# A change to a kernel

A Trainium2 kernel in raw Bass. Each change is traced through the code before it is run; then its result is given, and at the end why.

## The inputs

From the reference program:

~~~python
kernel_name = 'mk_audio_tower_d1_tok_audfeat512_r4_f529a3'
~~~

The reference program's inputs, by name, type and shape:

~~~text
x: float32 [8, 750, 23]
L0_tok_W: float32 [128, 115]
L0_tok_b: float32 [128]
L0_tok_gamma: float32 [128]
L0_tok_beta: float32 [128]
L0_attn_W_ih: float32 [256, 128]
L0_attn_W_hh: float32 [256, 256]
L0_attn_b_ih: float32 [256]
L0_attn_b_hh: float32 [256]
L0_attn_W_out: float32 [128, 256]
L0_attn_b_out: float32 [128]
L0_ffn_gate_w: float32 [4, 128]
L0_ffn_thr_w: float32 [1, 128]
L0_ffn_fc1_w: float32 [4, 128, 128]
L0_ffn_lora_A: float32 [4, 128, 16]
L0_ffn_lora_B: float32 [4, 16, 128]
L0_ffn_fc2_w: float32 [4, 128, 128]
~~~

## The kernel

This version passes the check below. Parts that the changes do not touch are left out, as marked.

~~~python
from contextlib import ExitStack
import concourse.bass as bass
from concourse import mybir
ALU = mybir.AluOpType
ACT = mybir.ActivationFunctionType
AX_X = mybir.AxisListType.X
F32 = mybir.dt.float32
F32R = mybir.dt.float32r
I32 = mybir.dt.int32
P = 128
EPS = 1e-5
def audio_tower(nc, x, tok_w, tok_b, tok_gamma, tok_beta, w_ih, w_hh, b_ih, b_hh, w_out, b_out,
                gate_w, thr_w, fc1_w, lora_a, lora_b, fc2_w, out):
    B, T, D = x.shape
    FEAT, PATCH = tok_w.shape
    CONTEXT = PATCH // D
    HID = w_hh.shape[0]
    KH = HID // P
    E, R = lora_a.shape[0], lora_a.shape[2]
    L = T - CONTEXT + 1
    CHUNKS = P // B
    G = 4
    STEPS = -(-L // (CHUNKS * G)) * G
    GROUPS = STEPS // G
    WARM = 20
    LAST = L - (CHUNKS - 1) * STEPS
    W = G * P
# ... lines 28 to 31 left out
    FIRST = GROUPS - WARM // G
    TOL = 2.0 ** -20
    assert KH == 2 and FEAT == P and E * ER == P and GROUPS % 2 == 0 and WARM % G == 0
    assert FULL % 2 == 0 and 0 < CUT < G and 2 * (WARM // G + 1) == GROUPS >= 6
    COLS = (CHUNKS - 1) * B
    with ExitStack() as ctx:
        def sb(name, shape, dt=F32):
            return ctx.enter_context(nc.sbuf_tensor(name, shape, dt))
# ... lines 40 to 45 left out
        wih_raw = sb("wih_raw", [P, KH, P])
        whh_raw = sb("whh_raw", [P, KH, HID])
# ... lines 48 to 50 left out
        gate_raw = sb("gate_raw", [ER, P])
        lorab_raw = sb("lorab_raw", [E * R, P])
        lora_a_sb = sb("lora_a_sb", [P, E, ER])
        tokw_t = sb("tokw_t", [PATCH, P])
        tok_bias = sb("tok_bias", [P, 1])
# ... lines 56 to 61 stand in the diff
        fc1_lo = sb("fc1_lo", [P, E * P], F32R)
        fc2_t = sb("fc2_t", [P, E * P])
        gate_t = sb("gate_t", [P, ER])
        lorab_t = sb("lorab_t", [P, E, ER])
        adapt = sb("adapt", [P, P])
        x_sb = sb("x_sb", [P, (STEPS + CONTEXT - 1) * D])
        x_piece = sb("x_piece", [P, 2, XW])
        patch_t = sb("patch_t", [PATCH, 2, W])
        y_sb = sb("y_sb", [P, GROUPS * W])
# ... lines 71 to 75 left out
        hb = sb("hb", [P, 2, W])
# ... lines 77 to 80 left out
        z_sb = sb("z_sb", [P, 2, W])
        h_tok = sb("h_tok", [P, GROUPS * W])
        a_in = sb("a_in", [P, GROUPS * W])
        state = sb("state", [P, KH, STEPS + 1, P])
        def h2_rows(g):
            return state[:, 0, bass.ds(G * g + 1, G), :]
        def z2_cols(g):
# ... lines 88 to 95 stand in the diff
        g_max = sb("g_max", [P, G])
        g_den = sb("g_den", [P, 2, G])
        g_inv = sb("g_inv", [P, 2, G])
        g_p = sb("g_p", [P, G, E])
        g_w = sb("g_w", [P, G, E])
# ... lines 101 to 105 left out
        w_feat = sb("w_feat", [P, W])
        hidden = sb("hidden", [P, 2, E, W])
        low = sb("low", [P, W])
        o_sb = sb("o_sb", [P, 2, W])
        diff = sb("diff", [P, KH, P])
        agree = sb("agree", [P, 1])
        cmp_col = sb("cmp_col", [P, 4])
        ok_f = sb("ok_f", [1, 1])
        ok_i = sb("ok_i", [1, 1], I32)
        bank = [ctx.enter_context(nc.psum_tensor(f"bank{i}", [P, W], F32)) for i in range(8)]
        names = """ident_zero ident_made x_landed x_landed2 tok_landed vec_landed rnn_landed fc1_landed ffn_landed
# ... lines 117 to 123 stand in the diff
            wf_ready fc1_done hidden_act hidden_dve low_done low_ready mix_done out_ready
            stored0 stored1 stored_cut"""
        S = {n: sem(n) for n in names.split()}
        def wait_past(eng, name, value):
            if not (isinstance(value, int) and value <= 0):
                eng.wait_ge(S[name], value)
        def wait_apart(eng, name, value):
            if not (isinstance(value, int) and value <= 0):
# ... lines 132 to 135 left out
        def group_of(u):
            return (u + FIRST) % GROUPS
        def one(j):
            return slice(j * P, (j + 1) * P)
        rb = [[bank[0], bank[1]], [bank[2], bank[3]]]
# ... lines 141 to 144 left out
        prep = [
            (0, [(tokw_raw[:, :], P, PATCH), (tokb_raw[:, :], 1, P)], [("tok_landed", 2)]),
            (0, [(wih_raw[:, m, :], P, P) for m in range(KH)] + [(vec_raw[:, :], 8, P)],
             [("rnn_landed", 2), ("vec_landed", 5)]),
            (3, [(fc1_raw[:, e, :], P, P) for e in range(E)], [("fc1_landed", 1)]),
            (1, [(whh_raw[:, m, k * P:(k + 1) * P], P, P) for m in range(KH) for k in range(KH)], []),
            (2, [(wout_raw[:, k * P:(k + 1) * P], P, P) for k in range(KH)]
             + [(gate_raw[:, :], ER, P), (lorab_raw[:, :], E * R, P)], [("ffn_landed", 6)]),
            (6, [(fc2_raw[:, e, :], P, P) for e in range(E)], []),
        ]
# ... lines 155 to 160 stand in the diff
            rows = STEPS + CONTEXT - 1
            early = (2 * G + CONTEXT - 1) * D
            def x_rows(a, b):
                sp.dma_start(x_sb[0:COLS, a:b], bass.AP(tensor=x.tensor, offset=a,
                             ap=[[STEPS * D, CHUNKS - 1], [T * D, B], [1, b - a]]))\
# ... lines 166 to 169 left out
            sp.dma_start(x_sb[COLS:P, 0:(LAST + CONTEXT - 1) * D],
                         bass.AP(tensor=x.tensor, offset=(CHUNKS - 1) * STEPS * D,
                                 ap=[[T * D, B], [1, (LAST + CONTEXT - 1) * D]])).then_inc(S["x_landed"], 16)
            x_rows(early, rows * D)
            sp.dma_start(wih_raw[:, :, :], w_ih.rearrange("(m h) i -> h m i", m=KH)).then_inc(S["rnn_landed"], 16)
            sp.dma_start(whh_raw[:, :, :], w_hh.rearrange("(m h) i -> h m i", m=KH)).then_inc(S["rnn_landed"], 16)
            sp.wait_ge(S["vec_zeroed"], 1)
            for r, v in ((4, b_ih), (6, b_hh)):
                sp.dma_start(vec_raw[r:r + 2, :], v.rearrange("(m h) -> m h", m=KH))\
# ... lines 179 to 189 left out
            def store(c0, n_chunks, g, half, steps, name):
                sp.dma_start(
                    bass.AP(tensor=out.tensor, offset=(c0 * STEPS + G * g) * P,
                            ap=[[STEPS * P, n_chunks], [L * P, B], [1, steps * P]]),
                    o_sb[c0 * B:(c0 + n_chunks) * B, half, 0:steps * P]).then_inc(S[name], 16)
            def store_all(n0):
                with sp.Fori(0, FULL // 2) as p:
# ... lines 197 to 205 left out
                with sp.Fori(FULL // 2 + 1, GROUPS // 2) as p:
# ... lines 207 to 218 left out
        def _(pool):
# ... lines 220 to 225 left out
            def piece(g, half):
                nc.gpsimd.tensor_copy(x_piece[:, half, :], x_sb[:, bass.ds(g * (G * D), XW)])\
# ... lines 228 to 231 left out
            with pool.Fori(1, GROUPS // 2) as p:
# ... lines 233 to 240 left out
            def inverse_std(half, ready, n, step, j0=0):
                wait_apart(pool, ready, n + 1)
                nc.gpsimd.tensor_scalar(ln_ve[:, half, j0:], ln_mv[:, half, j0:, 1], EPS, None, ALU.add)\
                    .then_inc(S[step], 1)
                pool.wait_ge(S[step], 2 * n + 1)
                nc.gpsimd.tensor_tensor(ln_rs[:, half, j0:], ln_ve[:, half, j0:], half_neg[:, j0:], ALU.pow)\
                    .then_inc(S[step], 1)
            pool.wait_ge(S["head_step"], HEAD_MOMENTS)
            nc.gpsimd.tensor_scalar(ln_ve[:, 0, 0:1], ln_mv[:, 0, 0:1, 1], EPS, None, ALU.add)\
                .then_inc(S["head_step"], 1)
            pool.wait_ge(S["head_step"], HEAD_VAR)
            nc.gpsimd.tensor_tensor(ln_rs[:, 0, 0:1], ln_ve[:, 0, 0:1], half_neg[:, 0:1], ALU.pow)\
# ... lines 253 to 267 stand in the diff
            for g in range(2, 5):
                z_copy(g, g % 2, g)
            inverse_std(0, "mv2_ready", GROUPS - 2, "ln2_step")
            z_copy(5, 1, 5)
            inverse_std(0, "mv2_ready", GROUPS - 1, "ln2_step")
            with pool.Fori(3, GROUPS // 2) as p:
# ... lines 274 to 277 left out
            with pool.If(ok == 0):
                with pool.Fori(0, GROUPS) as q:
                    inverse_std(0, "mv2_ready", GROUPS + q, "ln2_step")
                with pool.Fori(0, GROUPS // 2) as p:
# ... lines 282 to 285 left out
        def _(act):
            act.dma_start(tokb_raw[:, :], tok_b.rearrange("(a d) -> a d", a=1)).then_inc(S["tok_landed"], 16)
            def copied(dst, src):
                return nc.scalar.activation(dst, src, ACT.Copy)
# ... lines 290 to 292 left out
            with act.Fori(0, GROUPS // 2) as p:
                for half in range(2):
                    act.wait_ge(S["y_done"], 2 * p + half + 1)
                    nc.scalar.activation(y_sb[:, bass.ds((2 * p + half) * W, W)], bank[6 + half][:, :],
                                         ACT.Relu, bias=tok_bias[:, 0:1]).then_inc(S["y_ready"], 1)
            act.wait_ge(S["prep_done"], PREP_IH)
            copied(vecs[:, :], bank[0][:, KH * P:KH * P + 8])
            copied(wih_t[:, :], bank[0][:, 0:KH * P]).then_inc(S["prep_copied"], 1)
            act.wait_ge(S["prep_done"], PREP_FC1)
            copied(fc1_hi[:, :], bank[3][:, :]).then_inc(S["prep_copied"], 1)
            act.wait_ge(S["prep_done"], PREP_HH)
            copied(whh_t[:, :], bank[1][:, :]).then_inc(S["prep_copied"], 1)
            def bn_apply(u, half, j0=0, signal="hb_ready", j1=G):
                if not (isinstance(u, int) and u < 2):
                    act.wait_ge(S["h_done"], u - 1)
                nc.scalar.activation(hb[:, half, j0 * P:j1 * P],
                                     y_sb[:, bass.ds(group_of(u) * W + j0 * P, (j1 - j0) * P)], ACT.Identity,
                                     bias=bn_ab[:, 2:3], scale=bn_ab[:, 0:1]).then_inc(S[signal], 1)
            def keep_rows(u, half, j0=0):
                act.wait_ge(S["h_stats"], u + 1)
                copied(h_tok[:, bass.ds(group_of(u) * W + j0 * P, W - j0 * P)], h_bank[half][:, j0 * P:])\
                    .then_inc(S["h_kept"], 1)
            def keep_normed(u, half, j0=0):
                act.wait_ge(S["z_done"], u + 1)
                copied(a_in[:, bass.ds(group_of(u) * W + j0 * P, W - j0 * P)], z_bank[half][:, j0 * P:])\
                    .then_inc(S["a_ready"], 1)
            act.wait_ge(S["prep_done"], PREP_OUT)
            copied(wout_t[:, :], bank[2][:, 0:KH * P])
            copied(gate_t[:, :], bank[2][:, 2 * P:2 * P + ER])
            copied(lorab_t[:, :, 0:R], bank[2][:, 3 * P:3 * P + E * R].rearrange("p (e r) -> p e r", e=E))\
                .then_inc(S["prep_copied"], 1)
            act.wait_ge(S["prep_done"], PREP_FC2)
            copied(fc2_t[:, :], bank[6][:, :]).then_inc(S["prep_copied"], 1)
            act.wait_ge(S["bn_step"], 4)
            bn_apply(0, 0, signal="head_step", j1=1)
            bn_apply(0, 0, j0=1)
            act.wait_ge(S["prep_done"], len(prep) + 1)
            copied(adapt[:, :], h_bank[1][:, 0:P]).then_inc(S["adapt_done"], 1)
            bn_apply(1, 1)
            act.wait_ge(S["head_step"], HEAD_Z)
            head_cols = slice(FIRST * W, FIRST * W + P)
            copied(h_tok[:, head_cols], head_bank[:, 0:P]).then_inc(S["head_kept"], 1)
            keep_rows(0, 0, j0=1)
            act.wait_ge(S["head_step"], HEAD_BACK)
# ... lines 337 to 367 stand in the diff
                nc.scalar.activation(h_feat[:, :], wo_bank[:, :], ACT.Identity, bias=vecs[:, 2:3])\
                    .then_inc(S["hf_ready"], 1)
# ... lines 370 to 378 stand in the diff
                        if not first or g >= 3:
                            keep_z2(g - 3, g - 3)
                    if j == 2:
                        if first and g == 0:
                            keep_normed(GROUPS - 1, 1)
                        if not first or g >= 1:
# ... lines 385 to 395 stand in the diff
                copied(logit_f[:, :], gate_bank[:, 0:P]).then_inc(S["logit_ready"], 1)
            def unit(n, e, half):
                act.wait_ge(S["fc1_done"], E * n + e + 1)
                wait_past(act, "low_done", n - 1)
                nc.scalar.activation(hidden[:, half, e, :], fc_bank[e % 2][:, :], ACT.Relu)\
                    .then_inc(S["hidden_act"], 1)
            def spread_w(n):
                act.wait_ge(S["w_turned"], n + 1)
                wait_past(act, "low_ready", n)
                copied(w_feat[:, :], w_bank[:, :]).then_inc(S["wf_ready"], 1)
# ... lines 406 to 412 stand in the diff
            def widen_w(n):
                act.wait_ge(S["gate_step"], 10 * n + 10)
                wait_past(act, "w_turned", n)
                for j in range(G):
# ... lines 417 to 434 left out
            def experts(n0, hooks):
                logits(n0 + 1)
                for g in range(4):
                    group(g, n0 + g, g % 2, hook=hooks.get(g))
                with act.Fori(2, GROUPS // 2 - 1) as p:
                    for half in range(2):
# ... lines 441 to 451 stand in the diff
                        3: lambda: keep_z2(GROUPS - 1, GROUPS - 1)})
            act.wait_ge(S["ok_ready"], 1)
            ok = act.value_load(ok_i[0:1, 0:1], min_val=0, max_val=1)
            with act.If(ok == 0):
                with act.Fori(0, GROUPS) as q:
# ... lines 457 to 464 left out
        def _(dve):
# ... lines 466 to 471 left out
            for k in range(KH):
                nc.vector.memset(state[:, k, 0:2, :], 0.0).then_inc(S[f"state{k}"], 1)
# ... lines 474 to 478 left out
            def stats(g):
                wait_apart(dve, "y_ready", g + 1)
                nc.vector.bn_stats(bn_st[:, bass.ds(g, 1), :], y_sb[:, bass.ds(g * W, W)])\
                    .then_inc(S["bn_stats_done"], 1)
            def stats_short(g):
                wait_apart(dve, "y_ready", g + 1)
                nc.vector.bn_stats(bn_st[:, g, :], by_step(y_sb[:, g * W:(g + 1) * W])[:, :, 0:COLS])\
                    .then_inc(S["bn_stats_done"], 1)
            def stats_cut(g):
                dve.wait_ge(S["y_ready"], g + 1)
                nc.vector.bn_stats(bn_st[:, g, :], y_sb[:, g * W:g * W + CUT * P])
                nc.vector.bn_stats(bn_st[:, GROUPS, :], by_step(y_sb[:, g * W:(g + 1) * W])[:, CUT:G, 0:COLS])\
# ... lines 491 to 496 left out
            with dve.Fori(1, FULL // 2 + 1) as p:
# ... lines 498 to 507 left out
            nc.vector.tensor_tensor(bias_h[:, :], vecs[:, 4:6], vecs[:, 6:8], ALU.add)
            dve.wait_ge(S["prep_copied"], PREP_FC1)
            nc.vector.tensor_tensor(fc1_lo[:, :], bank[3][:, :], fc1_hi[:, :].bitcast(F32), ALU.subtract)\
# ... lines 511 to 516 left out
            nc.vector.tensor_tensor(bn_ab[:, 2:3], vecs[:, 1:2], bn_ab[:, 1:2], ALU.subtract)\
                .then_inc(S["bn_step"], 1)
            def ln1_stats(u, half, j0=0):
                wait_apart(dve, "h_done", u + 1)
                for j in range(j0, G):
                    last = nc.vector.bn_stats(ln_st[:, half, j, :], h_bank[half][:, one(j)])
                last.then_inc(S["h_stats"], 1)
            def ln1_moments(u, half, j0=0):
                wait_apart(dve, "h_stats", u + 1)
                for j in range(j0, G):
                    last = nc.vector.bn_aggr(ln_mv[:, half, j, :], ln_st[:, half, j, :])
                last.then_inc(S["ln_mv_ready"], 1)
            def ln1_norm(u, half, j0=0):
                dve.wait_ge(S["ln_step"], 2 * u + 2)
                dve.wait_ge(S["h_kept"], u + 1)
                wait_past(dve, "z_done", u - 1)
                for j in range(j0, G):
                    last = nc.vector.tensor_scalar(
# ... lines 535 to 543 stand in the diff
            dve.wait_ge(S["head_step"], HEAD_STATS)
            nc.vector.bn_aggr(ln_mv[:, 0, 0, :], ln_st[:, 0, 0, :]).then_inc(S["head_step"], 1)
            ln1_stats(0, 0, j0=1)
            ln1_moments(0, 0, j0=1)
            dve.wait_ge(S["head_step"], HEAD_RS)
            nc.vector.tensor_scalar(z_sb[:, 0, 0:P], head_bank[:, 0:P], ln_mv[:, 0, 0, 0:1], ln_rs[:, 0, 0:1],
                                    ALU.subtract, ALU.mult).then_inc(S["head_step"], 1)
# ... lines 551 to 573 stand in the diff
                                        ALU.add).then_inc(S["h2_ready"], 1)
            def h2_stats(q, n):
                wait_apart(dve, "h2_ready", n + 1)
                for j in range(G):
                    last = nc.vector.bn_stats(ln_st[:, 0, j, :], state[:, 0, bass.ds(G * q + j + 1, 1), :])
                last.then_inc(S["h2_stats"], 1)
            def h2_moments(n):
# ... lines 581 to 583 left out
                last.then_inc(S["mv2_ready"], 1)
            def h2_norm(q, n):
                dve.wait_ge(S["ln2_step"], 2 * n + 2)
                wait_past(dve, "z2_done", n)
                for j in range(G):
                    last = nc.vector.tensor_scalar(
# ... lines 590 to 599 stand in the diff
                        if j == 0:
                            h2_stats(g - 2, g - 2)
                        if j == 1:
                            h2_moments(g - 2)
                        if j == 2:
                            h2_norm(g - 2, g - 2)
                    if first and g == GROUPS - 1:
                        if j == 1:
                            split_z(0, 0, 0)
                        elif j == 2:
                            gates_a(0)
            def over_experts(v, n):
                return v.unsqueeze(2).to_broadcast([P, G, n])
            def gates_a(n):
# ... lines 614 to 618 left out
                nc.vector.tensor_tensor(g_in[:, :, 0:E], lg[:, :, 0:E], over_experts(g_max[:, :], E),
                                        ALU.subtract).then_inc(S["gate_step"], 1)
            def gates_b(n):
# ... lines 622 to 631 left out
                step(7, nc.vector.tensor_tensor(g_w[:, :, :], g_p[:, :, :],
                                                over_experts(g_inv[:, 1, :], E), ALU.subtract))
# ... lines 634 to 650 left out
            def add_up(g, n, half, earlier):
                dve.wait_ge(S["mix_done"], n + 1)
                wait_past(dve, f"stored{half}", 16 * earlier)
                nc.vector.tensor_tensor(by_step(o_sb[:, half, :]), by_step(mix_bank[:, :]), h2_rows(g), ALU.add)\
                    .then_inc(S["out_ready"], 1)
# ... lines 656 to 662 stand in the diff
                    gates_a(n + 1)
                if before:
                    weigh(n - 1)
                unit(n, 1, half)
                if a:
                    a()
                if more:
# ... lines 670 to 675 left out
            def experts(n0, hooks):
# ... lines 677 to 679 left out
                with dve.Fori(2, GROUPS // 2 - 1) as p:
                    for half in range(2):
                        group(2 * p + half, n0 + 2 * p + half, half, m0 + p)
                for half in range(2):
                    g = GROUPS - 2 + half
                    group(g, n0 + g, half, m0 + g // 2, more=(half == 0))
# ... lines 686 to 695 stand in the diff
                                    ALU.subtract).then_inc(S["diff_done"], 1)
            gates_b(0)
            dve.wait_ge(S["diff_turned"], 1)
            turned = cmp_bank[0:COLS, :].rearrange("p (a c) -> p a c", a=2)
            nc.vector.tensor_reduce(cmp_col[0:COLS, 0:2], turned, AX_X, ALU.max)
            nc.vector.tensor_reduce(cmp_col[0:COLS, 2:3], turned[:, 0, :], AX_X, ALU.min)\
                .then_inc(S["cmp_step"], 1)
            def agreement():
                dve.wait_ge(S["cmp_step"], 1)
                nc.vector.scalar_tensor_tensor(cmp_col[0:COLS, 3:4], cmp_col[0:COLS, 2:3], -1.0,
                                               cmp_col[0:COLS, 0:1], ALU.mult, ALU.max).then_inc(S["cmp_step"], 1)
                dve.wait_ge(S["cmp_step"], 2)
                nc.vector.scalar_tensor_tensor(agree[0:COLS, :], cmp_col[0:COLS, 1:2], TOL,
                                               cmp_col[0:COLS, 3:4], ALU.mult, ALU.is_ge).then_inc(S["cmp_step"], 1)
            def verdict():
                dve.wait_ge(S["cmp_turned"], 1)
                nc.vector.tensor_reduce(ok_f[:, :], cmp_bank[0:1, 0:COLS], AX_X, ALU.min)\
# ... lines 713 to 725 left out
            with dve.If(ok == 0):
                def redo_step(n, s, col):
                    dve.wait_ge(S["redo_pre"], n + 1)
                    for m in range(KH):
                        last = nc.vector.tensor_scalar(
                            state[:, m, bass.ds(s + 1, 1), bass.ds(col, B)], bank[m][:, 0:B],
                            bias_h[:, m:m + 1], 0.0, ALU.add, ALU.max)
                    last.then_inc(S["redo_state"], 1)
                dve.wait_ge(S["out_ready"], GROUPS)
                nc.vector.memset(state[:, :, 0, 0:B], 0.0).then_inc(S["redo_state"], 1)
                with dve.Fori(0, CHUNKS - 1) as c:
                    with dve.Fori(0, STEPS) as s:
                        redo_step(c * STEPS + s, s, c * B)
                    dve.wait_ge(S["redo_state"], (c + 1) * (STEPS + 1))
                    nc.vector.tensor_copy(state[:, :, 0, bass.ds(c * B + B, B)],
                                          state[:, :, STEPS, bass.ds(c * B, B)]).then_inc(S["redo_state"], 1)
                with dve.Fori(0, STEPS) as s:
                    redo_step((CHUNKS - 1) * STEPS + s, s, COLS)
                with dve.Fori(0, GROUPS) as q:
# ... lines 745 to 754 left out
        def _(pe):
            def turn(n):
# ... lines 757 to 759 left out
                for i, (src, rows, cols) in enumerate(sources):
                    last = nc.tensor.transpose(bank[b][0:cols, i * P:i * P + rows], src, ident[0:rows, 0:rows])
# ... lines 762 to 769 left out
            def patches(g, half):
                pe.wait_ge(S["piece_ready"], g + 1)
                wait_past(pe, "patch_copied", g - 1)
                for j in range(G):
                    last = nc.tensor.transpose(bank[4 + half][0:PATCH, one(j)],
# ... lines 775 to 789 left out
            with pe.Fori(2, GROUPS // 2) as p:
# ... lines 791 to 801 left out
            def ln1_turn(u, half, j0=0):
                pe.wait_ge(S["hb_ready"], u + 1)
                wait_past(pe, "h_kept", u - 1)
                for j in range(j0, G):
                    last = nc.tensor.transpose(h_bank[half][:, one(j)], hb[:, half, one(j)], ident[:, :])
                last.then_inc(S["h_done"], 1)
            def ln1_back(u, half, j0=0):
                pe.wait_ge(S["z_ready"], u + 1)
                wait_past(pe, "a_ready", u - 1)
                for j in range(j0, G):
                    last = nc.tensor.transpose(z_bank[half][:, one(j)], z_sb[:, half, one(j)], ident[:, :])
# ... lines 813 to 816 left out
            for e in range(E):
                last = nc.tensor.matmul(h_bank[1][ER * e:ER * (e + 1), 0:P], lorab_t[:, e, :],
                                        fc2_t[:, one(e)], start=True, stop=True)
# ... lines 820 to 822 left out
            nc.tensor.transpose(head_bank[:, 0:P], hb[:, 0, 0:P], ident[:, :]).then_inc(S["head_step"], 1)
            ln1_turn(0, 0, j0=1)
            pe.wait_ge(S["adapt_done"], 1)
            ln1_turn(1, 1)
# ... lines 827 to 876 stand in the diff
                mm = nc.tensor.matmul(wo_bank[:, :], wout_t[:, one(k)], state[:, k, bass.ds(G * q + 1, G), :],
                                      start=(k == 0), stop=(k == KH - 1))
                if k == KH - 1:
                    mm.then_inc(S["wout_done"], 1)
            def h2_turn(n):
                pe.wait_ge(S["hf_ready"], n + 1)
                wait_past(pe, "h2_ready", n)
                for j in range(G):
                    last = nc.tensor.transpose(h2_bank[:, one(j)], h_feat[:, one(j)], ident[:, :])
                last.then_inc(S["h2_done"], 1)
            def z2_turn(n):
                pe.wait_ge(S["z2_ready"], n + 1)
                wait_past(pe, "zf_ready", n)
# ... lines 890 to 901 stand in the diff
                        pe.wait_ge(S["a_ready"], GROUPS)
                    if j == 3 and (not first or g >= 2):
                        z2_turn(g - 2)
                    if not first or g >= 1:
                        if j < 2:
                            w_out(g - 1, j, g - 1)
                        elif j == 2:
                            h2_turn(g - 1)
                    if not more:
                        if j == 0:
                            gate(0, 0)
                        elif j == 1:
                            gate_turn(0)
                        elif j == 3:
                            gate(1, 1)
            def gate(n, half):
                pe.wait_ge(S["zc_ready"], n + 1)
                wait_past(pe, "gate_step", 10 * n - 7)
                for j in range(G):
                    last = nc.tensor.matmul(gate_bank[ER * j:ER * (j + 1), 0:P], gate_t[:, :],
                                            z_feat[:, half, one(j)], start=True, stop=True)
# ... lines 923 to 926 left out
            def fc1(n, e, half):
                if e == 3:
                    pe.wait_ge(S["hidden_dve"], n + 1)
                else:
                    wait_past(pe, "hidden_act", 3 * n + (-1, 0, 1)[e])
# ... lines 932 to 938 stand in the diff
            def low_rank(n, half):
                pe.wait_ge(S["hidden_act"], 3 * n + 3)
                pe.wait_ge(S["hidden_dve"], n + 1)
                wait_past(pe, "low_ready", n)
# ... lines 943 to 946 left out
            def w_turn(n):
                pe.wait_ge(S["w_ready"], n + 1)
                wait_past(pe, "wf_ready", n)
                for j in range(G):
                    last = nc.tensor.transpose(w_bank[:, one(j)], w_wide[:, j, :, :], ident[:, :])
                last.then_inc(S["w_turned"], 1)
            def mix(n):
                pe.wait_ge(S["low_ready"], n + 1)
                wait_past(pe, "out_ready", n)
                for j in range(G):
                    last = nc.tensor.matmul(mix_bank[:, one(j)], low[:, one(j)], adapt[:, :], start=True, stop=True)
# ... lines 958 to 976 left out
            def experts(n0, hooks):
                for g in range(4):
                    group(n0 + g, g % 2, before=(g > 0), **hooks.get(g, {}))
                with pe.Fori(2, GROUPS // 2 - 1) as p:
# ... lines 981 to 986 left out
            def compare():
                pe.wait_ge(S["diff_done"], 1)
                for k in range(KH):
                    nc.tensor.transpose(cmp_bank[0:COLS, one(k)], diff[:, k, 0:COLS], ident[:, :])
                    last = nc.tensor.transpose(cmp_bank[0:COLS, one(KH + k)], state[:, k, STEPS, 0:COLS],
                                               ident[:, :])
                last.then_inc(S["diff_turned"], 1)
            def finish_rnn():
                for k in range(KH):
                    w_out(GROUPS - 1, k, GROUPS - 1)
            def turn_agreement():
                pe.wait_ge(S["cmp_step"], 3)
                nc.tensor.transpose(cmp_bank[0:1, 0:COLS], agree[0:COLS, :], ident[0:COLS, 0:COLS])\
                    .then_inc(S["cmp_turned"], 1)
            def last_turn():
                pe.wait_ge(S["cmp_step"], 4)
# ... lines 1003 to 1012 stand in the diff
            experts(0, {0: {"a": finish_rnn, "b": turn_agreement},
                        1: {"b": last_turn},
                        2: {"b": lambda: z2_turn(GROUPS - 2)},
                        3: {"b": lambda: z2_turn(GROUPS - 1)}})
            pe.wait_ge(S["ok_ready"], 1)
            ok = pe.value_load(ok_i[0:1, 0:1], min_val=0, max_val=1)
            with pe.If(ok == 0):
                def redo_step(n, s, col):
                    pe.wait_ge(S["redo_state"], n)
                    for m in range(KH):
                        nc.tensor.matmul(bank[m][:, 0:B], wih_t[:, one(m)],
                                         a_in[:, bass.ds(s * P + col, B)], start=True, stop=False)
                        for k in range(KH):
                            last = nc.tensor.matmul(
                                bank[m][:, 0:B], whh_t[:, one(m * KH + k)],
                                state[:, k, bass.ds(s, 1), bass.ds(col, B)], start=False, stop=(k == KH - 1))
                    last.then_inc(S["redo_pre"], 1)
                with pe.Fori(0, CHUNKS - 1) as c:
                    with pe.Fori(0, STEPS) as s:
                        redo_step(c * (STEPS + 1) + s + 1, s, c * B)
                with pe.Fori(0, STEPS) as s:
                    redo_step((CHUNKS - 1) * (STEPS + 1) + s + 1, s, COLS)
                pe.wait_ge(S["redo_state"], CHUNKS * (STEPS + 1))
                pe.wait_ge(S["out_ready"], GROUPS)
                with pe.Fori(0, GROUPS) as q:
                    for k in range(KH):
# ... lines 1039 to 1049 left out
def kernel(**inputs):
# ... lines 1051 to 1060 left out
    B, T, D = inputs['x'].shape
    O, F = inputs['L0_tok_W'].shape
    out = nc.dram_tensor("out_dram", (B, T - F // D + 1, O), _mybir.dt.float32, kind="ExternalOutput").ap()
# ... lines 1064 to 1066 left out
~~~

## The check

Each version is built for the chip and then run in the instruction-level simulator with its race detector on. The run must end, and the outputs must be finite and agree with the reference within bounds. A version can fail by a data race, a semaphore race, a deadlock, NaN or inf, wrong values, a read of memory that it has not written, or a refusal by the build. The simulator fills memory that was never written with NaN and refuses most reads of bytes that still belong to an earlier tile. The race detector takes semaphore waits and drains, with what follows from them, as order. Queue order serves between TensorE's matmuls and transposes, except in the row-tile case below; on another engine it does not order a compute instruction's write after an earlier compute instruction's read, whatever the distance. It also counts as data races, when nothing orders them, two engines on one PSUM bank and 32-partition quadrant, reads included; two matmuls from different row tiles of one tiling mode into one bank and quadrant; and two Pool instructions in which different Q7 cores both read or both write the same 16 partitions, the cores being counted from each operand's start partition. A wait on an engine's compute instruction covers its earlier compute instructions. Most reads of SBUF or PSUM bytes last written under another tensor's name are refused, padding included.

## Change 1, to the kernel above

~~~diff
--- before.py
+++ after.py
@@ -56,6 +56,8 @@
         vecs = sb("vecs", [P, 8])
         bias_h = sb("bias_h", [P, KH])
         wih_t = sb("wih_t", [P, KH * P])
+        wih_hi = sb("wih_hi", [P, KH * P], F32R)
+        wih_lo = sb("wih_lo", [P, KH * P], F32R)
         whh_t = sb("whh_t", [P, KH * KH * P])
         wout_t = sb("wout_t", [P, KH * P])
         fc1_hi = sb("fc1_hi", [P, E * P], F32R)
@@ -88,8 +90,8 @@
             return y_sb[:, bass.ds(g * W, W)]
         h_feat = sb("h_feat", [P, W])
         z_feat = sb("z_feat", [P, 2, W])
-        z_hi = sb("z_hi", [P, 2, W], F32R)
-        z_lo = sb("z_lo", [P, 2, W], F32R)
+        part_hi = sb("part_hi", [P, 2, W], F32R)
+        part_lo = sb("part_lo", [P, 2, W], F32R)
         logit_f = sb("logit_f", [P, P])
         g_in = sb("g_in", [P, G, E + 1])
         g_exp = sb("g_exp", [P, G, E + 1])
@@ -117,7 +119,7 @@
             zeroed x_zeroed vec_zeroed prep_done prep_copied adapt_done
             piece_ready patch_done patch_copied y_done y_ready bn_stats_done bn_step bn_pool
             head_step head_kept hb_ready h_done h_stats h_kept ln_mv_ready ln_step z_ready z_done a_ready
-            pre0 pre1 state0 state1
+            wih_hi_ready wih_split in_hi_ready in_lo_ready in_used pre0 pre1 state0 state1
             diff_done diff_turned cmp_step cmp_turned ok_ready redo_pre redo_state
             wout_done hf_ready h2_done h2_ready h2_stats mv2_ready ln2_step z2_ready z2_done zf_ready
             fc1_split zc_ready zhi_ready zlo_ready gate_done logit_ready logit_turned gate_step gate_sum exp_ready w_ready w_turned
@@ -155,6 +157,12 @@
         PREP_TOK, PREP_IH, PREP_FC1, PREP_HH, PREP_OUT, PREP_FC2 = range(1, len(prep) + 1)
         HEAD_HB, HEAD_TURNED, HEAD_STATS, HEAD_MOMENTS, HEAD_VAR, HEAD_RS, HEAD_Z, HEAD_BACK, HEAD_A = range(1, 10)
         head_bank = bank[7]
+        WHOLE = 3
+        WARMUPS = WARM // G
+        SPLITS = WARMUPS - WHOLE + GROUPS
+        HEAD_PARITY = (WARMUPS + 1) % 2
+        def split_of(g):
+            return g + WARMUPS - WHOLE
         block = ctx.enter_context(nc.Block())
         @block.sync
         def _(sp):
@@ -253,15 +261,33 @@
                 .then_inc(S["head_step"], 1)
             inverse_std(0, "ln_mv_ready", 0, "ln_step", j0=1)
             inverse_std(1, "ln_mv_ready", 1, "ln_step")
-            with pool.Fori(1, GROUPS // 2) as p:
+            pool.wait_ge(S["wih_hi_ready"], 1)
+            nc.gpsimd.tensor_tensor(wih_lo[:, :], wih_t[:, :], wih_hi[:, :].bitcast(F32), ALU.subtract)\
+                .then_inc(S["wih_split"], 1)
+            def split_in(g, at, half):
+                n = split_of(g)
+                pool.wait_ge(S["in_hi_ready"], n + 1)
+                wait_past(pool, "in_used", n - 1)
+                nc.gpsimd.tensor_tensor(part_lo[:, half, :], a_in[:, bass.ds(at * W, W)],
+                                        part_hi[:, half, :].bitcast(F32), ALU.subtract)\
+                    .then_inc(S["in_lo_ready"], 1)
+            for i in range(WARMUPS):
                 for half in range(2):
-                    inverse_std(half, "ln_mv_ready", 2 * p + half, "ln_step")
+                    inverse_std(half, "ln_mv_ready", 2 * i + 2 + half, "ln_step")
+                if i >= 1:
+                    g = i + 2 - WARMUPS
+                    split_in(g, g % GROUPS, g % 2)
             def z_copy(g, half, n):
                 pool.wait_ge(S["zf_ready"], n + 1)
                 wait_apart(pool, "gate_done", n - 1)
                 nc.gpsimd.tensor_copy(z_feat[:, half, :], z2_cols(g)).then_inc(S["zc_ready"], 1)
-            with pool.Fori(0, GROUPS - 3) as q:
-                inverse_std(0, "mv2_ready", q, "ln2_step")
+            split_in(2, 2, 0)
+            split_in(3, 3, 1)
+            with pool.Fori(1, GROUPS // 2 - 1) as p:
+                for half in range(2):
+                    inverse_std(0, "mv2_ready", 2 * p + half - 2, "ln2_step")
+                    split_in(2 * p + half + 2, 2 * p + half + 2, half)
+            inverse_std(0, "mv2_ready", GROUPS - 4, "ln2_step")
             z_copy(0, 0, 0)
             z_copy(1, 1, 1)
             inverse_std(0, "mv2_ready", GROUPS - 3, "ln2_step")
@@ -337,31 +363,35 @@
             copied(a_in[:, head_cols], z_bank[0][:, 0:P]).then_inc(S["head_step"], 1)
             keep_rows(1, 1)
             bn_apply(2, 0)
-            def relu1(n, slot, a, parity, cols):
+            def relu1(n, slot, a, parity, j, cols):
                 act.wait_ge(S["pre1"], n + 1)
-                nc.scalar.activation(state[:, 1, slot, a:a + cols], rb[1][parity][:, 0:cols], ACT.Relu,
-                                     bias=bias_h[:, 1:2]).then_inc(S["state1"], 1)
-            def warm(i, more):
+                nc.scalar.activation(state[:, 1, slot, a:a + cols], rb[1][parity][:, j * P:j * P + cols],
+                                     ACT.Relu, bias=bias_h[:, 1:2]).then_inc(S["state1"], 1)
+            def split_in(g, at, half):
+                wait_past(act, "in_used", split_of(g) - 1)
+                copied(part_hi[:, half, :], a_in[:, bass.ds(at * W, W)]).then_inc(S["in_hi_ready"], 1)
+            copied(wih_hi[:, :], wih_t[:, :]).then_inc(S["wih_hi_ready"], 1)
+            for i in range(WARMUPS):
                 a, b = 2 * i + 2, 2 * i + 3
-                if isinstance(i, int) and i == 0:
-                    relu1(0, 1, B, 0, COLS)
+                parity = (i - WARMUPS) % 2
+                if i == 0:
+                    relu1(0, 1, B, HEAD_PARITY, 0, COLS)
                     keep_normed(0, 0, j0=1)
                 else:
                     keep_normed(a - 2, 0)
-                    relu1(G * i, 1, B, 0, COLS)
+                    relu1(G * i, 1, B, parity, 0, COLS)
                 bn_apply(b, 1)
-                relu1(G * i + 1, 0, B, 1, COLS)
+                relu1(G * i + 1, 0, B, parity, 1, COLS)
                 keep_rows(a, 0)
-                if more:
+                if i < WARMUPS - 1:
                     bn_apply(a + 2, 0)
-                relu1(G * i + 2, 1, B, 0, COLS)
+                relu1(G * i + 2, 1, B, parity, 2, COLS)
                 keep_normed(b - 2, 1)
                 keep_rows(b, 1)
-                relu1(G * i + 3, 0, B, 1, COLS)
-            warm(0, True)
-            with act.Fori(1, WARM // G - 1) as i:
-                warm(i, True)
-            warm(WARM // G - 1, False)
+                relu1(G * i + 3, 0, B, parity, 3, COLS)
+                if i >= 1:
+                    g = i + 2 - WARMUPS
+                    split_in(g, g % GROUPS, g % 2)
             def attn_out(n):
                 act.wait_ge(S["wout_done"], n + 1)
                 wait_past(act, "h2_done", n)
@@ -370,9 +400,11 @@
             def keep_z2(q, n):
                 act.wait_ge(S["z2_done"], n + 1)
                 copied(z2_cols(q), z2_bank[:, :]).then_inc(S["zf_ready"], 1)
-            def main(g):
+            def main(g, parity):
                 first = isinstance(g, int)
                 for j in range(G):
+                    if j == 1 and (not first or g + 2 < GROUPS):
+                        split_in(g + 2, g + 2, parity)
                     if j == 0:
                         if first and g == 0:
                             keep_normed(GROUPS - 2, 0)
@@ -385,11 +417,12 @@
                             attn_out(g - 1)
                     if first and g == GROUPS - 1:
                         if j == 1:
+                            act.wait_ge(S["in_used"], SPLITS)
                             split_z(0, 0, 0)
                             logits(0)
                         elif j == 3:
                             exponentials(0)
-                    relu1(WARM + G * g + j, bass.ds(G * g + j + 1, 1), 0, j % 2, P)
+                    relu1(WARM + G * g + j, bass.ds(G * g + j + 1, 1), 0, parity, j, P)
             def logits(n):
                 act.wait_ge(S["gate_done"], n + 1)
                 wait_past(act, "logit_turned", n)
@@ -406,7 +439,7 @@
             def split_z(g, n, half):
                 act.wait_ge(S["zf_ready"], n + 1)
                 wait_past(act, "fc1_done", E * (n - 1))
-                copied(z_hi[:, half, :], z2_cols(g)).then_inc(S["zhi_ready"], 1)
+                copied(part_hi[:, half, :], z2_cols(g)).then_inc(S["zhi_ready"], 1)
             def exponentials(n):
                 act.wait_ge(S["gate_step"], 10 * n + 3)
                 nc.scalar.activation(g_exp[:, :, :], g_in[:, :, :], ACT.Exp).then_inc(S["exp_ready"], 1)
@@ -441,11 +474,13 @@
                         group(2 * p + half, n0 + 2 * p + half, half)
                 group(GROUPS - 2, n0 + GROUPS - 2, 0, left=1)
                 group(GROUPS - 1, n0 + GROUPS - 1, 1, left=0)
-            for g in range(3):
-                main(g)
-            with act.Fori(3, GROUPS - 1) as g:
-                main(g)
-            main(GROUPS - 1)
+            for g in range(4):
+                main(g, g % 2)
+            with act.Fori(2, GROUPS // 2 - 1) as p:
+                for parity in range(2):
+                    main(2 * p + parity, parity)
+            for g in (GROUPS - 2, GROUPS - 1):
+                main(g, g % 2)
             keep_z2(GROUPS - 3, GROUPS - 3)
             experts(0, {0: lambda: attn_out(GROUPS - 1),
                         2: lambda: keep_z2(GROUPS - 2, GROUPS - 2),
@@ -535,9 +570,9 @@
                         z_sb[:, half, one(j)], h_tok[:, bass.ds(group_of(u) * W + j * P, P)],
                         ln_mv[:, half, j, 0:1], ln_rs[:, half, j:j + 1], ALU.subtract, ALU.mult)
                 last.then_inc(S["z_ready"], 1)
-            def relu0(n, slot, a, parity, cols):
+            def relu0(n, slot, a, parity, j, cols):
                 dve.wait_ge(S["pre0"], n + 1)
-                nc.vector.tensor_scalar(state[:, 0, slot, a:a + cols], rb[0][parity][:, 0:cols],
+                nc.vector.tensor_scalar(state[:, 0, slot, a:a + cols], rb[0][parity][:, j * P:j * P + cols],
                                         bias_h[:, 0:1], 0.0, ALU.add, ALU.max).then_inc(S["state0"], 1)
             dve.wait_ge(S["head_step"], HEAD_TURNED)
             nc.vector.bn_stats(ln_st[:, 0, 0, :], head_bank[:, 0:P]).then_inc(S["head_step"], 1)
@@ -551,23 +586,21 @@
             ln1_stats(1, 1)
             ln1_norm(0, 0, j0=1)
             ln1_moments(1, 1)
-            def warm(i):
+            for i in range(WARMUPS):
                 a, b = 2 * i + 2, 2 * i + 3
-                relu0(G * i, 1, B, 0, COLS)
-                if isinstance(i, int) and i == 0:
+                parity = (i - WARMUPS) % 2
+                relu0(G * i, 1, B, HEAD_PARITY if i == 0 else parity, 0, COLS)
+                if i == 0:
                     ln1_norm(1, 1)
                 ln1_stats(a, 0)
-                relu0(G * i + 1, 0, B, 1, COLS)
+                relu0(G * i + 1, 0, B, parity, 1, COLS)
                 ln1_moments(a, 0)
                 ln1_stats(b, 1)
-                relu0(G * i + 2, 1, B, 0, COLS)
+                relu0(G * i + 2, 1, B, parity, 2, COLS)
                 ln1_moments(b, 1)
                 ln1_norm(a, 0)
-                relu0(G * i + 3, 0, B, 1, COLS)
+                relu0(G * i + 3, 0, B, parity, 3, COLS)
                 ln1_norm(b, 1)
-            warm(0)
-            with dve.Fori(1, WARM // G) as i:
-                warm(i)
             def h2(q, n):
                 dve.wait_ge(S["h2_done"], n + 1)
                 nc.vector.tensor_tensor(h2_rows(q), by_step(h2_bank[:, :]), by_step(h_tok[:, bass.ds(q * W, W)]),
@@ -590,10 +623,10 @@
                         z_sb[:, 0, one(j)], state[:, 0, bass.ds(G * q + j + 1, 1), :],
                         ln_mv[:, 0, j, 0:1], ln_rs[:, 0, j:j + 1], ALU.subtract, ALU.mult)
                 last.then_inc(S["z2_ready"], 1)
-            def main(g):
+            def main(g, parity):
                 first = isinstance(g, int)
                 for j in range(G):
-                    relu0(WARM + G * g + j, bass.ds(G * g + j + 1, 1), 0, j % 2, P)
+                    relu0(WARM + G * g + j, bass.ds(G * g + j + 1, 1), 0, parity, j, P)
                     if j == 3 and (not first or g >= 1):
                         h2(g - 1, g - 1)
                     if not first or g >= 2:
@@ -656,7 +689,7 @@
             def split_z(g, n, half):
                 dve.wait_ge(S["zhi_ready"], n + 1)
                 wait_past(dve, "fc1_done", E * (n - 1))
-                nc.vector.tensor_tensor(z_lo[:, half, :], z2_cols(g), z_hi[:, half, :].bitcast(F32), ALU.subtract)\
+                nc.vector.tensor_tensor(part_lo[:, half, :], z2_cols(g), part_hi[:, half, :].bitcast(F32), ALU.subtract)\
                     .then_inc(S["zlo_ready"], 1)
             def group(g, n, half, pair, more=True, before=True, a=None, b=None):
                 if more:
@@ -686,10 +719,12 @@
                 weigh(n0 + GROUPS - 1)
                 add_up(GROUPS - 1, n0 + GROUPS - 1, 1, m0 + GROUPS // 2 - 1)
             for g in range(2):
-                main(g)
-            with dve.Fori(2, GROUPS - 1) as g:
-                main(g)
-            main(GROUPS - 1)
+                main(g, g)
+            with dve.Fori(1, GROUPS // 2 - 1) as p:
+                for parity in range(2):
+                    main(2 * p + parity, parity)
+            for g in (GROUPS - 2, GROUPS - 1):
+                main(g, g % 2)
             dve.wait_ge(S["state0"], WARM + STEPS + 1)
             dve.wait_ge(S["state1"], WARM + STEPS + 1)
             nc.vector.tensor_tensor(diff[:, :, 0:COLS], state[:, :, 0, B:P], state[:, :, STEPS, 0:COLS],
@@ -827,50 +862,64 @@
             keep_clock(z_bank[0], 7)
             pe.wait_ge(S["head_step"], HEAD_Z)
             nc.tensor.transpose(z_bank[0][:, 0:P], z_sb[:, 0, 0:P], ident[:, :]).then_inc(S["head_step"], 1)
-            def project(parity, col, cols):
+            def project(parity, j0, j1, at):
                 for m in range(KH):
-                    nc.tensor.matmul(rb[m][parity][:, 0:cols], wih_t[:, one(m)],
-                                     a_in[:, bass.ds(col, cols)], start=True, stop=False)
-            def recur(n, parity, rhs, cols):
-                for k in range(KH):
-                    pe.wait_ge(S["state0" if k == 0 else "state1"], n + 1)
-                    for m in range(KH):
-                        mm = nc.tensor.matmul(rb[m][parity][:, 0:cols], whh_t[:, one(m * KH + k)],
-                                              rhs(k), start=False, stop=(k == KH - 1))
-                        if k == KH - 1:
-                            mm.then_inc(S["pre0" if m == 0 else "pre1"], 1)
-            WARM_COL = (STEPS - WARM) * P
+                    nc.tensor.matmul(rb[m][parity][:, j0 * P:j1 * P], wih_t[:, one(m)],
+                                     a_in[:, at * W + j0 * P:at * W + j1 * P], start=True, stop=True)
+            def project_whole(parity, m, at):
+                nc.tensor.matmul(rb[m][parity][:, :], wih_t[:, one(m)], a_in[:, bass.ds(at * W, W)],
+                                 start=True, stop=True)
+            def project_parts(g, parity, m):
+                n = split_of(g)
+                if m == 0:
+                    pe.wait_ge(S["in_hi_ready"], n + 1)
+                    pe.wait_ge(S["in_lo_ready"], n + 1)
+                for i, (w, a) in enumerate(((wih_hi, part_hi), (wih_hi, part_lo), (wih_lo, part_hi))):
+                    mm = nc.tensor.matmul(rb[m][parity][:, :], w[:, one(m)], a[:, parity, :],
+                                          start=(i == 0), stop=(i == 2))
+                if m == KH - 1:
+                    mm.then_inc(S["in_used"], 1)
+            def recur(n, parity, j, rhs, cols, last):
+                for m in range(KH):
+                    for k in range(KH):
+                        if m == 0:
+                            pe.wait_ge(S["state0" if k == 0 else "state1"], n + 1)
+                        mm = nc.tensor.matmul(rb[m][parity][:, j * P:j * P + cols], whh_t[:, one(m * KH + k)],
+                                              rhs(k), start=False, stop=(k == KH - 1),
+                                              skip_group_check=True)
+                    mm.then_inc(S["pre0" if m == 0 else "pre1"], 1)
             pe.wait_ge(S["fc1_split"], 1)
             pe.wait_ge(S["head_step"], HEAD_A)
-            project(0, WARM_COL, COLS)
-            def warm(i, more):
+            project(HEAD_PARITY, 0, 1, FIRST)
+            for i in range(WARMUPS):
                 a, b = 2 * i + 2, 2 * i + 3
-                for j in range(G):
-                    recur(G * i + j, j % 2, lambda k: state[:, k, j % 2, B:P], COLS)
-                    if isinstance(i, int) and i == 0 and j == 0:
+                parity = (i - WARMUPS) % 2
+                for j in range(G):
+                    recur(G * i + j, HEAD_PARITY if i == j == 0 else parity, j,
+                          lambda k: state[:, k, j % 2, B:P], COLS, j == G - 1 or i == j == 0)
+                    if i == 0 and j == 0:
                         ln1_back(0, 0, j0=1)
                         ln1_turn(2, 0)
                         pe.wait_ge(S["a_ready"], 1)
                         pe.wait_ge(S["head_kept"], 1)
-                    if j < G - 1:
-                        project((j + 1) % 2, WARM_COL + (G * i + j + 1) * P, COLS)
-                    elif more:
-                        pe.wait_ge(S["a_ready"], i + 2)
-                        project(0, WARM_COL + (G * i + G) * P, COLS)
-                    else:
-                        project(0, 0, P)
+                        project(parity, 1, G, FIRST)
+                    elif i + 1 < WHOLE:
+                        if j == 3 or (i > 0 and j == 2):
+                            pe.wait_ge(S["a_ready"], i + 2)
+                            for m in (range(KH) if i == 0 else (j - 2,)):
+                                project_whole(1 - parity, m, FIRST + i + 1)
+                    elif j >= 2:
+                        if i + 1 == WHOLE and j == 2:
+                            pe.wait_ge(S["wih_split"], 1)
+                        project_parts(i + 1 - WARMUPS, 1 - parity, j - 2)
                     if j == 0:
                         ln1_back(b - 2, 1)
                     elif j == 1:
                         ln1_turn(b, 1)
-                    elif j == 2 and more:
+                    elif j == 2 and i < WARMUPS - 1:
                         ln1_turn(a + 2, 0)
                     elif j == 3:
                         ln1_back(a, 0)
-            warm(0, True)
-            with pe.Fori(1, WARM // G - 1) as i:
-                warm(i, True)
-            warm(WARM // G - 1, False)
             def w_out(q, k, n):
                 if k == 0:
                     wait_past(pe, "hf_ready", n)
@@ -890,12 +939,14 @@
                 for j in range(G):
                     last = nc.tensor.transpose(z2_bank[:, one(j)], z_sb[:, 0, one(j)], ident[:, :])
                 last.then_inc(S["z2_done"], 1)
-            def main(g, more):
+            def main(g, parity):
                 first = isinstance(g, int)
-                for j in range(G):
-                    recur(WARM + G * g + j, j % 2, lambda k: state[:, k, bass.ds(G * g + j, 1), :], P)
-                    if j < G - 1 or more:
-                        project((j + 1) % 2, (G * g + j + 1) * P, P)
+                more = not first or g < GROUPS - 1
+                for j in range(G):
+                    recur(WARM + G * g + j, parity, j, lambda k: state[:, k, bass.ds(G * g + j, 1), :], P,
+                          j == G - 1)
+                    if j >= 2 and more:
+                        project_parts(g + 1, 1 - parity, j - 2)
                     if first and g == 0 and j == 1:
                         ln1_back(GROUPS - 1, 1)
                     if j == 3 and first and g == 0:
@@ -932,7 +983,7 @@
                 if e == 0:
                     pe.wait_ge(S["zhi_ready"], n + 1)
                     pe.wait_ge(S["zlo_ready"], n + 1)
-                for i, (w, z) in enumerate(((fc1_hi, z_hi), (fc1_hi, z_lo), (fc1_lo, z_hi))):
+                for i, (w, z) in enumerate(((fc1_hi, part_hi), (fc1_hi, part_lo), (fc1_lo, part_hi))):
                     mm = nc.tensor.matmul(fc_bank[e % 2][:, :], w[:, one(e)], z[:, half, :],
                                           start=(i == 0), stop=(i == 2))
                 mm.then_inc(S["fc1_done"], 1)
@@ -1003,10 +1054,12 @@
                 h2_turn(GROUPS - 1)
             pe.wait_ge(S["h_kept"], GROUPS)
             for g in range(2):
-                main(g, True)
-            with pe.Fori(2, GROUPS - 1) as g:
-                main(g, True)
-            main(GROUPS - 1, False)
+                main(g, g)
+            with pe.Fori(1, GROUPS // 2 - 1) as p:
+                for parity in range(2):
+                    main(2 * p + parity, parity)
+            for g in (GROUPS - 2, GROUPS - 1):
+                main(g, g % 2)
             pe.wait_ge(S["state0"], WARM + STEPS + 1)
             pe.wait_ge(S["state1"], WARM + STEPS + 1)
             compare()
~~~

### Trace

1. Hunks in order.
   - New SBUF `wih_hi`, `wih_lo` (F32R, 1 KiB per partition each).
   - `z_hi`/`z_lo` renamed to `part_hi`/`part_lo`, now shared with the RNN input.
   - New semaphores `wih_hi_ready wih_split in_hi_ready in_lo_ready in_used`.
   - Constants `WHOLE`, `WARMUPS`, `SPLITS`, `HEAD_PARITY`, and `split_of`.
   - Pool: the `wih_lo` subtract, `split_in`, reordered `inverse_std` loops.
   - ACT: `relu1` reads a column block, `split_in` writes `part_hi`, warm loop unrolled, `main` by parity, `in_used` wait before `split_z(0,0,0)`.
   - DVE: `relu0` the same way, loops unrolled or paired.
   - PE: a group's input projection fills a whole bank `rb[m][parity]`, `recur` adds onto one 128-column block, loops paired.

2. Constants. `2 * (WARM // G + 1) == GROUPS` with WARM = 20 and G = 4 gives GROUPS = 12, WARMUPS = 5, FIRST = 7, HEAD_PARITY = 0. `split_of(g)` = g + 2. SPLITS = 14. `project_parts` runs for g = -2..11, which is 14 increments of `in_used`, so the SPLITS wait is met.

3. Does `recur` write a bank that a relu still reads? `recur(n)` waits `state0` >= n+1 before its m=0, k=0 matmul, and the initial memset counts one, so relu0(n-1) has left `rb[0][parity]`. `rb[1]` is written in the m=1 pass, after `pe.wait_ge(S["state0" if k == 0 else "state1"], n + 1)` has run for k=1, so relu1(n-1) has left it. Relu0(n) then reads `rb[0]` while PE writes `rb[1]`: different banks.

4. Do projections into bank 1-parity meet readers? The earliest is j=2 of a warm group (j=3 for i=0). `recur` at j=0 waited for the previous group's last relu on both engines. For i=0 the head step uses bank 0 at column 0, `project(1, 1, G, FIRST)` fills bank 1 columns 128..511, and `project_whole(0, m, 8)` comes at j=3, after step 0's relus. No overlap.

5. Accumulation. Each projection is one `start=True` chain over the columns in use, which clears the bits and sets them again on those columns. The four `recur` blocks then use `start=False`, with no new `start=True` in that bank and quadrants before the next group. The Trainium skill's PSUM page says a matmul without `first_mm` adds where the bit is set, so the sums are right. `skip_group_check=True` covers the group check as far as the printed lines show.

6. PE reads of `a_in` in whole groups. i=0, j=3 waits `a_ready` >= 2 and reads u=1 (group 8). i=1, j=2 waits >= 3 and reads u=2 (group 9). Both counts match `keep_normed`.

7. `part_hi`/`part_lo` reuse. `split_in` number n waits `in_used` >= n-1, so chunk n-2, which used the same half, is consumed. PE waited for `in_lo_ready` first, so Pool's read is finished too. ACT's `act.wait_ge(S["in_used"], SPLITS)` guards `split_z(0, 0, 0)`, and DVE follows through `zhi_ready`.

8. Pool order and deadlock. After warm i=1: `inverse_std` for 4 and 5, then `split_in(-2)`, served by ACT at the end of i=1. PE needs it at i=2, j=2. After i=4: `split_in(2)` and `split_in(3)`, then p=1..4 gives mv2 0..7 with splits 4..11, then mv2 8. That is the former 0..8 range. In main, ACT's split g+2 waits `in_used` >= g+3, reached by PE at group g-1, j=3. No cycle is seen.

9. `wih_hi`: ACT writes it, Pool waits `wih_hi_ready`, PE waits `wih_split` at i=2, j=2 before its first use. Every reader has a writer and a wait.

10. Does ACT's `split_in` read of `a_in` follow ACT's own write? `copied(part_hi[:, half, :], a_in[:, bass.ds(at * W, W)])` waits only on `in_used`, and at n=0 not even that, since the value is -1. By contrast `split_z` waits for ACT's own `zf_ready` before reading what `keep_z2` wrote. So each split needs order from elsewhere.
    - i=1: g=-2, at=10, which is u=3. `keep_normed(b - 2, 1)` with b=5 writes exactly u=3, in this same iteration.
    - ACT order in i=1: `relu1(6)`, `keep_normed(3)`, `keep_rows(5)`, `relu1(7)`, `split_in(-2, 10, 0)`.

11. Could a wait between them imply that `keep_normed(3)` has completed? It raises `a_ready` to 4.
    - `keep_rows(5)` waits `h_stats` >= 6, from DVE, which needs `h_done` 6, from `ln1_turn(5)` at j=1. That needs `hb_ready` 6 and `h_kept` 4, both earlier on ACT.
    - `relu1(7)` waits `pre1` >= 8, from `recur(7)`, which needs `state1` >= 8, that is `relu1(6)`, issued before `keep_normed(3)`.
    - PE work before `recur(7)` waits at most `a_ready` >= 3, in the j=2 `project_whole`, plus `hb_ready` 7 and `h_kept` 5 in `ln1_turn(6)`. None is 4. `ln1_back(4)` comes after `recur(7)` and waits only 3.
    No path reaches `keep_normed(3)`, so the read of group 10 is unordered with its write.

12. Other trips. i=2 reads u=4, written at the top of i=2 before `relu1(8)`; `recur(9)` waits for `relu1(8)` and ACT then waits for `pre1` of step 9, so that write is covered. i=3 reads u=5 from i=2, i=4 reads u=6 from the top of i=3, and main reads u=7 and up, written earlier still. Only i=1 is tight.

13. Does queue order close it? Between two compute instructions of one engine the check takes semaphore waits and drains as order, and queue order only between TensorE's matmuls and transposes, the row-tile case apart. The Trainium skill's PSUM page calls ScalarE's queue strict FIFO, but the VectorE page reports a ScalarE accumulator output read stale by the next op without a semaphore. Two ACT instructions stand between here, which makes stale values unlikely, but neither is a completion wait. Pool's read of the same group is covered through `in_hi_ready`.

14. Weighing. Banks, counts, reuse and loop order all close. What remains is the SBUF read of `a_in` group 10 by `split_in` at i=1, whose write by `keep_normed(3)` no wait covers, and it occurs on every run. The forecast is a data race on `a_in`. The doubt is whether the detector grants order to a same-engine read two instructions after the write.

Verdict before the run: it fails with a data race (chance of passing: 30 in 100).

### Result

The version failed with a data race.

~~~text
RaceCondition: Single-core race (core 0)
READ(a_in) without proper synchronization with prior op WRITE(a_in) which is Activation instruction #50, but this READ is only synchronized with Activation instructions through #49.
Prior Instruction I-657 : ACT Activation wait:S[z_done]>=4 out=[dt.float32@a_in_set+5120:[[6144, 128], [1, 512]]] in=[dt.float32@bank7_set:[[512, 128], [1, 512]], 0, 1, 0] func=ActivationFunctionType.Copy  update:S[a_ready]++1
Current Instruction I-662 : ACT Activation out=[dt.float32r@part_hi_set:[[1024, 128], [1, 512]]] in=[dt.float32@a_in_set+5120:[[6144, 128], [1, 512]], 0, 1, 0] func=ActivationFunctionType.Copy  update:S[in_hi_ready]++1
~~~

## Trying a fix

Steps 10 and 11 found this fault. I-657 is `keep_normed(3)`, waiting `z_done` >= 4 and raising `a_ready`, as Activation instruction #50. I-662 is `split_in(-2, 10, 0)`, ordered only through #49. A repair must wait for `a_ready` >= i + 3 before each warm split.

~~~diff
--- before.py
+++ after.py
@@ -392,4 +392,5 @@
                 if i >= 1:
                     g = i + 2 - WARMUPS
+                    act.wait_ge(S["a_ready"], g + WARMUPS + 1)
                     split_in(g, g % GROUPS, g % 2)
             def attn_out(n):
~~~

For i = 1..4 the wait asks for 4, 5, 6 and 7, raised by `keep_normed(3)` to `keep_normed(6)`, all issued earlier on the same queue, so it cannot deadlock. Main splits read u = 7..11 and then older groups, with `pre1` waits after their writes. Pool's read follows through `in_hi_ready`. The remaining risk is a later fault hidden by this one, in left-out lines or in accuracy; the printed counts close. Chance of passing: 85 in 100.

The patched version passed the check.

The run confirms that the wait on `a_ready` closes the race, and the check found no second fault; the patched version was not run on a chip. The patch cures the fault. "A repair must wait for `a_ready` >= i + 3 before each warm split" is too strong: only i = 1 lacks order. At i = 2 to 4 later `pre1` waits already cover the writes, so the new waits there are redundant.

## Why change 1 failed

The deciding rule is the check's: ACT's issue order does not order a read after an earlier ACT write to SBUF, so a drain or a chain of waits must do it, reaching the increment of that write or of a later ACT compute instruction. Before the change the printed readers of `a_in` were PE matmuls, ordered by PE's waits on `head_step` and `a_ready`, such as `pe.wait_ge(S["a_ready"], i + 2)` and the later wait for `GROUPS`. The new ACT reader took over no such wait.

Harm on a chip is not run and unclear. The Trainium skill's VectorE page reports a ScalarE accumulator output read stale by the next op, but here two instructions stand between.

The trace in hindsight. The forecast was right. Steps 10 and 11 decided it, and their counts hold when recounted: u = 3, group 10, `pre1` >= 8, `state1` >= 8, `h_stats` >= 6, and 3 as PE's largest earlier wait on `a_ready`. Step 12's "main reads u=7 and up, written earlier still" is loose: main's splits read groups 2 to 11, which are u = 7 to 11 and then u = 0 to 4, and u = 10 and 11 are written by `keep_normed` inside `main(0)`, though whole groups before their reads.

Step 14's doubt, whether the detector grants order to a same-engine read with two instructions between it and the write, is settled: it does not. Step 5's remark that `skip_group_check=True` covers the group check is borne out: the patched version passed the check. Step 12's claim that the other trips are covered is borne out for main's reads of u = 7 to 11, whose writes no new wait reaches. For i = 2 to 4, and for main's reads of u = 0 to 4, it rests on the code, since the new waits reach those writes too.

To carry over. When a change adds an instruction on an engine other than TensorE that reads bytes the same engine wrote earlier, look for a drain or a chain of waits that reaches the increment of that write or of a later compute instruction of that engine, and work out the guard's value on the first trip, where `wait_past` may emit nothing.
